# A change to a kernel

A Trainium2 kernel in raw Bass. Each change is traced through the code before it is run; then its result is given, and at the end why.

## The inputs

From the reference program:

~~~python
kernel_name = 'mk_recurrent_d4_jaxref_r8_5c59cd'
~~~

The reference program's inputs, by name, type and shape:

~~~text
L0_attn_resid_pre: float32 [4, 512, 128]
L0_attn_W_Q: float32 [16, 128, 64]
L0_attn_b_Q: float32 [16, 64]
L0_attn_W_K: float32 [16, 128, 64]
L0_attn_b_K: float32 [16, 64]
L0_attn_W_V: float32 [16, 128, 64]
L0_attn_b_V: float32 [16, 64]
L0_attn_W_O: float32 [16, 64, 128]
L0_attn_b_O: float32 [128]
L0_attn_ln1_w: float32 [128]
L0_attn_ln1_b: float32 [128]
L0_attn_ln2_w: float32 [128]
L0_attn_ln2_b: float32 [128]
L0_ffn_Wr: float32 [128, 16]
L0_ffn_br: float32 [16]
L0_ffn_W1: float32 [16, 128, 128]
L0_ffn_b1: float32 [16, 128]
L0_ffn_g1: float32 [16, 128]
L0_ffn_be1: float32 [16, 128]
L0_ffn_W2: float32 [16, 128, 128]
L0_ffn_b2: float32 [16, 128]
L1_attn_Wq: float32 [128, 32]
L1_attn_Wk: float32 [128, 32]
L1_attn_Wvdown: float32 [128, 32]
L1_attn_Wvup: float32 [32, 128]
L1_ffn_router_w: float32 [128, 8]
L1_ffn_router_b: float32 [8]
L1_ffn_expert_w: float32 [8, 128, 128]
L1_ffn_expert_b: float32 [8, 128]
L2_attn_W_in: float32 [512, 128]
L2_attn_conv_w: float32 [256, 1, 3]
L2_attn_conv_b: float32 [256]
L2_attn_W_x: float32 [96, 256]
L2_attn_W_dt: float32 [256, 64]
L2_attn_b_dt: float32 [256]
L2_attn_A_log: float32 [256, 16]
L2_attn_D_param: float32 [256]
L2_attn_W_out: float32 [128, 256]
L2_attn_gamma: float32 [128]
L2_attn_beta: float32 [128]
L2_ffn_rw1: float32 [128, 128]
L2_ffn_rb1: float32 [128]
L2_ffn_rw2: float32 [128, 8]
L2_ffn_rb2: float32 [8]
L2_ffn_we1: float32 [8, 128, 512]
L2_ffn_be1: float32 [8, 512]
L2_ffn_we2: float32 [8, 512, 128]
L2_ffn_be2: float32 [8, 128]
L3_attn_M_init: float32 [128, 128]
L3_attn_eta_w: float32 [128]
L3_attn_eta_b: float32 [1]
L3_attn_alpha_w: float32 [128]
L3_attn_alpha_b: float32 [1]
L3_attn_gate_w: float32 [128]
L3_attn_gate_b: float32 [1]
L3_attn_vg_w1: float32 [128, 128]
L3_attn_vg_w2: float32 [128, 128]
L3_ffn_router_w: float32 [8, 128]
L3_ffn_w_fc: float32 [8, 512, 128]
L3_ffn_w_proj: float32 [8, 128, 512]
L3_ffn_shared_fc: float32 [512, 128]
L3_ffn_shared_proj: float32 [128, 512]
~~~

## The kernel

This version passes the check below. Parts that the changes do not touch are left out, as marked.

~~~python
from contextlib import ExitStack
import concourse.bass as bass
from concourse import mybir
F32 = mybir.dt.float32
F32R = mybir.dt.float32r
U32 = mybir.dt.uint32
I32 = mybir.dt.int32
ALU = mybir.AluOpType
ACT = mybir.ActivationFunctionType
AX = mybir.AxisListType
P = 128
D = 128
B, S = 4, 512
T = S // P
# ... lines 15 to 17 left out
def build(nc, I, out):
    ctx = ExitStack()
    with ctx:
        def sb(name, shape, dt=F32, c=ctx, side="left"):
            return c.enter_context(nc.sbuf_tensor(name, shape, dt, side=side, allow_name_mangling=True))
        def sbr(name, shape, dt=F32, c=None):
            return sb(name, shape, dt, c, "right")
# ... lines 25 to 28 left out
            def link(ins):
                n[0] += 1
                ins.then_inc(chain, 1)
                eng.wait_ge(chain, n[0])
            return link
        PS = ctx.enter_context(nc.psum_tensor("banks", [P, 8, 512], F32))
# ... lines 35 to 38 left out
        causal = sb("causal", [P, 7 * P])
# ... lines 40 to 145 left out
        with ExitStack() as c:
# ... lines 147 to 216 left out
            late = [
# ... lines 218 to 225 left out
            with block:
                @block.sync
                def _(sp):
# ... lines 229 to 236 left out
                    sp.dma_start(xsort.rearrange("(i p) d -> p i d", p=P),
                                 zrow[:, :].unsqueeze(1).to_broadcast([P, 48, D])).then_inc(s_zrow, 16)
                    sp.wait_ge(s_pad, 16 * len(padded))
                @block.scalar
                def _(act):
# ... lines 242 to 247 left out
                    nc.scalar.activation(Aneg[:, :, :], Aneg[:, :, :], ACT.Exp).then_inc(s_alog, 1)
# ... lines 249 to 255 left out
                def _(g):
# ... lines 257 to 267 left out
                    nc.gpsimd.memset(causal[:, :], 1.0).then_inc(s_const, 1)
# ... lines 269 to 353 left out
        def transpose_tiles(pe, bank, src, ready, count=0):
# ... lines 355 to 358 left out
        def mm(o, l, r, start=True, stop=True):
            return nc.tensor.matmul(o, l, r, start=start, stop=stop)
# ... lines 361 to 366 left out
        def end_stage(*more):
            nums = sorted(h.num for h in (*lsems, *more))
# ... lines 369 to 469 left out
        def layer0():
# ... lines 471 to 475 left out
            sc, nm, ex, rc, pn = (lsem(f"a0_{k}") for k in ("scores", "neg_max", "exps", "inv_sums", "probs"))
            trA, trB, ptA, ptB = lsem("a0_trA"), lsem("a0_trB"), lsem("a0_ptA"), lsem("a0_ptB")
            pv, zs, cc, tz = lsem("a0_pv"), lsem("a0_z_stored"), lsem("a0_tail_shares"), lsem("a0_zeroed")
# ... lines 479 to 483 left out
                "tiles_T", "tiles_T_stored", "hidden", "var", "rstd", "normed", "hidden_T", "gelus", "outs", "outs_stored"))
            yst = [lsem(f"f0_stored{i}") for i in range(2)]
# ... lines 486 to 492 stand in the diff
            NS = (2 * B * S + E * (P - 1)) // P
            NF = (NS + 3) // 4
            OFF = [0, 257, 514, 899]
            PW = 1412
            uses = {}
# ... lines 498 to 538 stand in the diff
            first_bank = {("xnt", 0): 4, ("x1t", 0): 5, ("logits", 0): 6}
            with ExitStack() as c:
# ... lines 541 to 546 left out
                QT = sbr("QT", [P, 2, S], c=c)
                KT = sbr("KT", [P, 2, S], c=c)
# ... lines 549 to 557 stand in the diff
                minus = sbr("minus", [P, P], c=c)
# ... lines 559 to 590 left out
                GB = sbr("GB0", [P, 2, 4 * NF], c=c)
# ... lines 592 to 599 left out
                GT = PTS[:, 0, :, :].rearrange("p i (e d) -> p i e d", e=4)
                YO = PTS[:, 1, :, :].rearrange("p i (e d) -> p i e d", e=4)
                YG = V[:, 0, 0:2, :, :]
                YC = V[:, 0, 2, :, :]
                def rep3(ap, n):
# ... lines 605 to 610 stand in the diff
                HB = 3
# ... lines 612 to 615 left out
                numbers = iota[:, 0, 0:E].unsqueeze(1).to_broadcast([P, NT, E])
                with nc.Block() as block:
# ... lines 618 to 632 left out
                    def _(g):
# ... lines 634 to 641 left out
                        nc.gpsimd.tensor_copy(G[64:65, :, :], bO[64:65, :].unsqueeze(1).to_broadcast([1, 2, P])).then_inc(tz, 1)
# ... lines 643 to 652 left out
                        def again(b):
                            for t in range(T):
                                m = b * T + t
                                g.wait_ge(xn, m + 1)
                                if b:
# ... lines 658 to 669 stand in the diff
                        def out_norm(b):
                            g.wait_ge(sn, b + 1)
                            plink(nc.gpsimd.tensor_tensor(MT[:, :, :], MT[:, :, :], ln2w[:, :].unsqueeze(1).to_broadcast([P, T, D]), ALU.mult))
                            plink(nc.gpsimd.tensor_tensor(MT[:, :, :], MT[:, :, :], ln2b[:, :].unsqueeze(1).to_broadcast([P, T, D]), ALU.add))
                            nc.gpsimd.tensor_tensor(SA4[:, b, :, :], SA4[:, b, :, :], MT[:, :, :], ALU.add).then_inc(s_done, 1)
                        def scatter(i):
# ... lines 676 to 678 left out
                            k, m = divmod(i, NT)
                            nc.gpsimd.indirect_dma_start(xsort[:, :], bass.IndirectOffsetOnAxis(SLU[:, i:i + 1], 0),
                                                         XN4[:, m // T, m % T, :], None).then_inc(scat, 16)
# ... lines 682 to 700 stand in the diff
                            plink(nc.gpsimd.tensor_scalar(rs4[:, u % 2, :], mv4[:, u % 2, :, 1], EPS, None, ALU.add))
# ... lines 702 to 712 left out
                    def _(pe):
# ... lines 714 to 718 left out
                        def spare(key):
                            kind, b = key[0], key[1] if len(key) > 1 else 0
                            o = take(key)
                            if kind in "qk":
                                w = WQ if kind == "q" else WK
                                if kind == "q" and b % NP == 0:
                                    pe.wait_ge(m7, uses["x1t", b // NP] + 1)
# ... lines 726 to 734 left out
                            elif kind == "logits":
                                pe.wait_ge(m7, uses["xnt", b] + 1)
# ... lines 737 to 744 left out
                            elif kind == "cc" or kind == "g":
                                if kind == "cc":
                                    pe.wait_ge(cc, NP * (b + 1))
# ... lines 748 to 755 left out
                            elif kind == "o":
                                t = key[2]
                                pe.wait_ge(zs, NP * (b + 1))
# ... lines 759 to 768 left out
                            elif kind == "sel":
                                pe.wait_ge(el, 1)
                                mm(o[:, 0:4 * NF], g1[:, :], OHT[:, :])
# ... lines 772 to 816 stand in the diff
                                pe.wait_ge(gx[g % 3], 16 * (g // 3 + 1))
# ... lines 818 to 824 stand in the diff
                            u = g - 1
# ... lines 826 to 856 left out
                        pe.wait_ge(m7, uses["x1t", 0] + 1)
# ... lines 858 to 865 left out
                        spare(("g", 0))
                        spare(("q", 0))
                        spare(("k", 0))
                        pe.wait_ge(tz, 7)
                        for n in range(NG + LAG):
                            if n >= LAG:
# ... lines 872 to 881 stand in the diff
                        for t in range(T):
                            spare(("o", B - 1, t))
# ... lines 884 to 893 left out
                    def _(act):
                        def spare(key):
                            kind, b = key[0], key[1] if len(key) > 1 else 0
                            if kind not in ("q", "k", "xnt", "x1t", "v"):
                                return
                            act.wait_ge(mp, uses[key] + 1)
                            src = PS[:, bank_of(key), :]
                            if kind == "q":
                                nc.scalar.activation(QT[:, b % 2, :], src, ACT.Identity, bias=bQs[:, b % NP:b % NP + 1],
                                                     scale=0.125).then_inc(m7, 1)
                            elif kind == "k":
                                nc.scalar.activation(KT[:, b % 2, :], src, ACT.Identity,
                                                     bias=bK[:, b % NP:b % NP + 1]).then_inc(m7, 1)
                            elif kind == "xnt":
                                nc.scalar.activation(XNT[:, :], src, ACT.Copy).then_inc(m7, 1)
                            elif kind == "x1t":
                                nc.scalar.activation(X1T[:, b % 2, :], src, ACT.Identity, bias=ln1b[:, :],
                                                     scale=ln1w[:, :]).then_inc(m7, 1)
                            elif kind == "v":
                                t, half = divmod(key[2], 2)
# ... lines 914 to 930 stand in the diff
                                act.wait_ge(tp, g + 1)
                                if g >= 2:
                                    act.wait_ge(hd, g - 1)
                                nc.scalar.activation(XTL[:, g % 2, :], PS[:, g % 2, :], ACT.Identity, bias=ones[:, 0:1]).then_inc(xe, 1)
                            u = g - 3
                            if 0 <= u < NF:
# ... lines 937 to 939 left out
                                for i in range(4):
                                    a = 4 * u + i
                                    last = nc.scalar.activation(GT[:, u % 2, i, :], four(4 + u % 2)[:, i, :], ACT.Gelu,
                                                                bias=GB[:, 1, a:a + 1], scale=GB[:, 0, a:a + 1])
# ... lines 944 to 952 left out
                        spare(("x1t", 0))
                        for i in range(8):
                            t, half = divmod(i, 2)
                            act.wait_ge(vp, i + 1)
                            nc.scalar.activation(V[:, 0, 4 * half:4 * half + 4, t, :],
                                                 PS[:, i % 4, :].rearrange("p (j d) -> p j d", j=4), ACT.Copy).then_inc(vs, 1)
# ... lines 959 to 976 stand in the diff
                        act.wait_ge(trB, NG)
                        act.wait_ge(pv, NG)
# ... lines 979 to 986 left out
                    def _(v):
# ... lines 988 to 1002 left out
                        def tail_sums(b):
                            v.wait_ge(m7, uses["x1t", b] + 1)
# ... lines 1005 to 1009 left out
                        def spare(key):
                            kind, b = key[0], key[1] if len(key) > 1 else 0
                            if kind in ("q", "k", "xnt", "x1t", "v"):
                                return
                            v.wait_ge(mp, uses[key] + 1)
                            o = PS[:, bank_of(key), :]
                            if kind == "logits":
                                nc.vector.tensor_tensor(LG0[:, b * T:(b + 1) * T, :], o[:, 0:64].rearrange("p (t e) -> p t e", e=E),
                                                        br0[:, :].unsqueeze(1).to_broadcast([P, T, E]), ALU.add)
                                nc.vector.tensor_copy(VT[:, :, :], o[:, 64:88].rearrange("p (j a) -> p j a", a=3)).then_inc(m7, 1)
                                v.wait_ge(m7, uses[key] + 1)
                                if b >= 2:
                                    v.wait_ge(mp, uses["cc", b - 2] + 1)
                                nc.vector.tensor_tensor(VTS[:, :, :, :], VT[:, :, :].unsqueeze(3).to_broadcast([P, 8, 3, 16]),
                                                        headsel[:, :, :].unsqueeze(2).to_broadcast([P, 8, 3, 16]),
                                                        ALU.mult).then_inc(vts, 1)
                            elif kind in ("cc", "g"):
                                after = b + 1 if kind == "cc" else b
                                if kind == "cc":
                                    last = nc.vector.tensor_copy(CT[0:48, 0:3, :], o[0:48, 0:3 * P].rearrange("p (t q) -> p t q", t=3))
                                else:
                                    v.wait_ge(tz, 6)
                                if after < B:
                                    last = nc.vector.tensor_copy(G[0:48, after % 2, :], o[0:48, 3 * P:4 * P])
                                last.then_inc(m7, 1)
                            elif kind == "o":
                                t = key[2]
                                nc.vector.tensor_tensor(SA4[:, b, t, :], o[:, 0:P], XN4[:, b, t, :], ALU.add).then_inc(m7, 1)
                            elif kind == "w1":
                                w = W1[:, 4 * b:4 * b + 4, :].rearrange("p e h -> p (e h)")
                                nc.vector.scalar_tensor_tensor(w, o, -1.0 / P, w, ALU.mult, ALU.add).then_inc(m7, 1)
                            elif kind == "rank":
                                nc.vector.tensor_copy(SC0[:, :, :].rearrange("p m e -> p (m e)"), o[:, 0:256])
                                nc.vector.tensor_copy(TOT[:, :, :], o[:, 256:512].rearrange("p (m e) -> p e m", e=E)).then_inc(m7, 1)
                            elif kind == "sel":
                                nc.vector.tensor_copy(GB[:, 0, :], o[:, 0:4 * NF])
                                nc.vector.tensor_copy(GB[:, 1, :], o[:, 64:64 + 4 * NF]).then_inc(m7, 1)
# ... lines 1047 to 1054 left out
                        def out_apply(b):
# ... lines 1056 to 1059 left out
                            for t in range(T):
                                last = nc.vector.tensor_scalar(MT[:, t, :], SA4[:, b, t, :], mv2[:, t, 0:1], rc2[:, t:t + 1],
# ... lines 1062 to 1094 stand in the diff
                                    v.wait_ge(mp, uses["cc", b - 1] + 1)
                                e0 = PR0[:, q % 2, :, P:P + 2 * 385 + 1:385].rearrange("p s t -> p t s")
                                shares = CC[:, 0:240].rearrange("p (t x) -> p t x", x=80)[:, :, 2 * j:2 * j + 2]
                                nc.vector.tensor_tensor(shares, e0, R[:, T * q:T * q + 3, :], ALU.mult).then_inc(cc, 1)
                        def route(part):
# ... lines 1100 to 1128 left out
                            elif part == 7:
                                v.wait_ge(m7, uses["rank",] + 1)
# ... lines 1131 to 1153 left out
                            elif part == 11:
# ... lines 1155 to 1158 left out
                                link(nc.vector.tensor_tensor(TE[:, :, :], places[0:1, 0:4 * NF].unsqueeze(2).to_broadcast([1, 4 * NF, E]),
                                                             CUM[0:1, :].unsqueeze(1).to_broadcast([1, 4 * NF, E]), ALU.is_ge))
                            elif part == 12:
                                link(nc.vector.reduce_sum(TEF[:, :], TE[:, :, :], AX.X))
                                link(nc.vector.tensor_scalar(TEF[:, :], TEF[:, :], float(E - 1), None, ALU.min))
                                link(nc.vector.tensor_tensor(TEP[:, :].rearrange("o (g i) -> o g i", i=4),
                                                             TEF[:, :].rearrange("o (g i) -> o g i", i=4),
# ... lines 1166 to 1173 stand in the diff
                                v.wait_ge(hd, u + 1)
                                for i in range(4):
# ... lines 1176 to 1192 left out
                        for i in range(4):
                            last = nc.vector.memset(radix[:, i:i + 1], float(E ** i))
                        link(last)
                        stats(0)
                        apply(0)
                        tail_sums(0)
# ... lines 1199 to 1231 stand in the diff
                                    route(part)
                            if b == B - 1:
                                for part in PLACE_AT.get(i, ()):
# ... lines 1235 to 1251 left out
        def layer1():
            dv, pl = lsem("a1_dve_steps"), lsem("a1_pool_steps")
            var, rs, xn, xt, xts = (lsem(f"a1_{k}") for k in ("var", "rstd", "xn", "xT", "xT_stored"))
            qk, qks, vp, vs, sc = (lsem(f"a1_{k}") for k in ("qk", "qk_stored", "v", "v_stored", "scores"))
            sm, fi, fd, nm, ex, inv = (lsem(f"a1_{k}") for k in ("masked", "fills", "filled", "neg_max", "exps", "inv_sums"))
            tr, pt, pv, so = (lsem(f"a1_{k}") for k in ("transposes", "pT", "pv", "s_stored"))
# ... lines 1258 to 1263 left out
            with ExitStack() as c:
                XT = sbr("XT1", [P, 2, S], c=c)
                QK = sbr("QK", [P, 2, S], c=c)
                V = sbr("V1", [P, 2, T, D], c=c)
# ... lines 1268 to 1270 left out
                NM = sbr("NM1", [P, T], c=c)
                MX = sbr("MX1", [P, T], c=c)
                L = sbr("L1", [P, 2, T], c=c)
                R = sbr("R1", [P, 2, T], c=c)
# ... lines 1275 to 1279 left out
                with nc.Block() as block:
# ... lines 1281 to 1298 left out
                    def _(pe):
# ... lines 1300 to 1302 left out
                        def queries_keys(j):
                            pe.wait_ge(xts, j + 1)
                            pe.wait_ge(sm, T * j)
                            for i, w in enumerate((wqp, wkp)):
                                mm(PS[:, 6 + i, :], w[:, :], XT[:, j % 2, :]).then_inc(qk, 1)
                        def logits(j):
# ... lines 1309 to 1341 left out
                        def transposes(b, t):
                            n = T * b + t
                            pe.wait_ge(ex, n + 1)
# ... lines 1345 to 1350 left out
                        def values(b, t):
# ... lines 1352 to 1355 left out
                            last.then_inc(pv, 1)
# ... lines 1357 to 1362 left out
                        for j in range(B + 1):
                            b = j - 1
                            front, back, more = j < B, j > 0, j + 1 < B
# ... lines 1366 to 1408 left out
                    def _(act):
# ... lines 1410 to 1414 left out
                        def store_qk(j):
                            if j:
                                act.wait_ge(sc, T * j)
                            for i in range(2):
                                act.wait_ge(qk, 2 * j + i + 1)
                                nc.scalar.activation(QK[:, i, :], PS[:, 6 + i, :], ACT.Copy).then_inc(qks, 1)
                        def router(j):
                            act.wait_ge(shifted, j + 1)
                            nc.scalar.activation(PR[:, :, 0:NE], PR[:, :, 0:NE], ACT.Exp).then_inc(expd, 1)
                        def store_v(j):
                            act.wait_ge(vp, j + 1)
                            if j >= 2:
                                act.wait_ge(pv, T * (j - 1))
                            nc.scalar.activation(V[:, j % 2, :, :].rearrange(flat), PS[:, 0, :], ACT.Copy).then_inc(vs, 1)
                        def exps(j, t):
                            act.wait_ge(nm, T * j + t + 1)
                            nc.scalar.activation(SC[:, j % 2, t, :], SC[:, j % 2, t, :], ACT.Exp, bias=NM[:, t:t + 1],
                                                 accum_out=L[:, j % 2, t:t + 1]).then_inc(ex, 1)
# ... lines 1433 to 1441 left out
                        def store_pt(b, t):
                            n = T * b + t
                            act.wait_ge(tr, n + 1)
                            if n >= 2:
                                act.wait_ge(pv, n - 1)
                            nc.scalar.activation(PT[:, t % 2, :], PS[:, 4 + t % 2, :], ACT.Copy).then_inc(pt, 1)
                        def store_s(b, t):
                            act.wait_ge(pv, T * b + t + 1)
# ... lines 1450 to 1452 left out
                            nc.scalar.activation(SA[:, t, :], PS[:, 4 + t % 2, 0:P], ACT.Copy,
                                                 scale=R[:, b % 2, t:t + 1]).then_inc(so, 1)
# ... lines 1455 to 1467 left out
                        for j in range(B + 1):
                            b = j - 1
                            front, back, more = j < B, j > 0, j + 1 < B
# ... lines 1471 to 1504 left out
                    def _(v):
# ... lines 1506 to 1531 left out
                        def row_max(j, t):
                            n = T * j + t
                            v.wait_ge(fd, n + 1)
                            if n >= T:
                                v.wait_ge(ex, n - T + 1)
                            link(nc.vector.reduce_max(MX[:, t:t + 1], SC[:, j % 2, t, :], AX.X))
                            nc.vector.tensor_scalar(NM[:, t:t + 1], MX[:, t:t + 1], -1.0, None, ALU.mult).then_inc(nm, 1)
# ... lines 1539 to 1546 left out
                        def inverse(b):
                            v.wait_ge(ex, T * b + T)
                            nc.vector.reciprocal(R[:, b % 2, :], L[:, b % 2, :]).then_inc(inv, T)
# ... lines 1550 to 1570 left out
                        for j in range(B + 1):
                            b = j - 1
                            front, back, more = j < B, j > 0, j + 1 < B
# ... lines 1574 to 1614 left out
        def layer2():
# ... lines 1616 to 1621 left out
            bm, ex, scn, hc, ya, yi = (lsem(f"a2_{k}") for k in ("inputs", "decays", "scans", "outs", "y", "y_begun"))
# ... lines 1623 to 1626 left out
            NS, NE = 16, 8
# ... lines 1628 to 1630 left out
            def use(*key):
                uses[key] = len(uses)
# ... lines 1633 to 1655 left out
            with ExitStack() as c:
# ... lines 1657 to 1681 left out
                with nc.Block() as block:
# ... lines 1683 to 1730 left out
                    def _(pe):
                        def spare(key):
                            kind, b = key[0], key[1]
                            i = uses[key]
                            if i:
                                pe.wait_ge(m0, i)
                            o = PS[:, 0, :]
                            xt = XT[:, b % 2, 1:S + 1]
                            if kind == "xnt":
                                for t in range(T):
                                    pe.wait_ge(xn, b * T + t + 1)
                                    last = nc.tensor.transpose(o[:, t * P:(t + 1) * P], XN4[:, b, t, :], ident[:, :])
                            elif kind == "r1":
                                last = mm(o, rw1[:, :], xt)
                            elif kind == "logits":
                                pe.wait_ge(m0, read("r1", b))
                                for t in range(T):
                                    last = mm(o[:, t * NE:(t + 1) * NE], H1[:, t * P:(t + 1) * P], rw2[:, 0:NE])
                            elif kind == "c":
                                m = key[2]
                                if b == 0 and m == 0:
                                    pe.wait_ge(wj, 2)
                                    pe.wait_ge(zd, 1)
                                for j in range(3):
                                    last = mm(o, WJ[:, m, j, :], XT[:, b % 2, j:j + S], start=j == 0, stop=j == 2)
                            elif kind == "dbc":
                                for m in range(2):
                                    last = mm(o[0:96, :], WxT[:, m, :], XM[:, m, :], start=m == 0, stop=m == 1)
                            elif kind == "dt":
                                last = mm(o, WdtT[0:96, key[2], :], DBC)
                            elif kind == "wT":
                                pe.wait_ge(wgs, b + 1)
                                for t in range(T):
                                    last = nc.tensor.transpose(o[0:NE, t * P:(t + 1) * P], WG2[:, b % 2, t, :], ident[:, :])
                            elif kind == "bias":
                                for t in range(T):
                                    last = mm(o[:, t * P:(t + 1) * P], WGT[0:NE, t * P:(t + 1) * P], be2f[0:NE, :])
                            elif kind == "z":
                                last = mm(o, WinT[:, 2 + key[2], :], xt)
                            elif kind == "wo":
                                pe.wait_ge(yz, b + 1)
                                for t in range(T):
                                    for m in range(2):
                                        last = mm(o[:, t * P:(t + 1) * P], ZS[:, m, t * P:(t + 1) * P], WoutT[:, m, :],
                                                  start=m == 0, stop=m == 1)
                            last.then_inc(mp, 1)
# ... lines 1777 to 1843 left out
                    def _(act):
# ... lines 1845 to 1939 left out
                        for k in range(NK):
                            b, n = divmod(k, NS)
                            more = b + 1 < B
# ... lines 1943 to 1982 left out
                    def _(v):
# ... lines 1984 to 2107 left out
                        for k in range(NK):
                            b, n = divmod(k, NS)
                            more = b + 1 < B
# ... lines 2111 to 2198 left out
        def layer3(fcT, pjT):
# ... lines 2200 to 2221 left out
            NC = S // CH
            NT = B * T
            NM = B * NC
            NS = (2 * B * S + E * (P - 1)) // P
            with ExitStack() as c:
# ... lines 2227 to 2252 left out
                NG = (NS + 7) // 8
# ... lines 2254 to 2846 left out
~~~

## The check

Each version is built for the chip and then run in the instruction-level simulator with its race detector on. The run must end, and the outputs must be finite and agree with the reference within bounds. A version can fail by a data race, a semaphore race, a deadlock, NaN or inf, wrong values, a read of memory that it has not written, or a refusal by the build. The simulator fills memory that was never written with NaN and refuses most reads of bytes that still belong to an earlier tile. The race detector takes semaphore waits and drains, with what follows from them, as order. Queue order serves between TensorE's matmuls and transposes, except in the row-tile case below; on another engine it does not order a compute instruction's write after an earlier compute instruction's read, whatever the distance. It also counts as data races, when nothing orders them, two engines on one PSUM bank and 32-partition quadrant, reads included; two matmuls from different row tiles of one tiling mode into one bank and quadrant; and two Pool instructions in which different Q7 cores both read or both write the same 16 partitions, the cores being counted from each operand's start partition. A wait on an engine's compute instruction covers its earlier compute instructions. Most reads of SBUF or PSUM bytes last written under another tensor's name are refused, padding included.

## Change 1, to the kernel above

~~~diff
--- before.py
+++ after.py
@@ -486,7 +486,12 @@
             yg, ad, gt = s_back[0], lsem("f0_added"), lsem("f0_gate")
             wt, wts, wo = (lsem(f"f0_choices_{k}") for k in ("turned", "stored", "biases"))
             NP = 8
-            NG = B * NP * T
+            NR = 3
+            NG = B * NP * NR
+            TILES = ((1, 0), (2,), (3,))
+            SLOT = [257, 0, 0, 0]
+            DONE = (2, 3, 4)
+            BLOCKS = (3, 3, 4)
             LAG = 3
             E = 16
             NT = B * T
@@ -498,41 +503,38 @@
             def use(*key):
                 uses[key] = len(uses)
             use("xnt", 0), use("x1t", 0), use("logits", 0), use("g", 0), use("q", 0), use("k", 0)
-            slot = {}
+            def other(b, u):
+                if b == B - 1:
+                    if u == 0:
+                        return ("rank",)
+                    if u == 1:
+                        return ("cc", b - 1)
+                    if u < 6:
+                        return ("o", b - 1, u - 2)
+                    return ("sel",) if u == 8 else None
+                if u == 0 and b:
+                    return ("cc", b - 1)
+                if u < 5 and b:
+                    return ("o", b - 1, u - 1)
+                if b == 0 and 1 <= u < 5:
+                    return ("w1", u - 1)
+                if u == 5:
+                    return ("xnt", b + 1)
+                if u == 6:
+                    return ("x1t", b + 1)
+                if u == 7:
+                    return ("logits", b + 1)
+                return ("v", b + 1, u - 8) if u >= 8 else None
+            first_of, second_of = {}, {}
             for n in range(NG):
-                b, i = divmod(n, NP * T)
-                q, t = divmod(n, T)
-                if t in (0, 2):
-                    key = ("qk"[t // 2], q + 1) if q + 1 < B * NP else None
-                else:
-                    u = 2 * (i // T) + t // 2
-                    key = None
-                    if b == B - 1:
-                        if u == 0:
-                            key = ("rank",)
-                        elif u == 1:
-                            key = ("cc", b - 1)
-                        elif u < 6:
-                            key = ("o", b - 1, u - 2)
-                        elif u == 8:
-                            key = ("sel",)
-                    elif u == 0 and b:
-                        key = ("cc", b - 1)
-                    elif u < 5 and b:
-                        key = ("o", b - 1, u - 1)
-                    elif b == 0 and 1 <= u < 5:
-                        key = ("w1", u - 1)
-                    elif u == 5:
-                        key = ("xnt", b + 1)
-                    elif u == 6:
-                        key = ("x1t", b + 1)
-                    elif u == 7:
-                        key = ("logits", b + 1)
-                    elif u >= 8:
-                        key = ("v", b + 1, u - 8)
-                if key:
-                    slot[n] = key
-                    use(*key)
+                q, r = divmod(n, NR)
+                b, j = divmod(q, NP)
+                more = q + 1 < B * NP
+                first_of[n] = (("q", q + 1) if more else None, other(b, 2 * j), other(b, 2 * j + 1))[r]
+                second_of[n] = ("k", q + 1) if r == 1 and more else None
+                for key in (first_of[n], second_of[n]):
+                    if key:
+                        use(*key)
             use("cc", B - 1)
             for t in range(T):
                 use("o", B - 1, t)
@@ -549,9 +551,9 @@
                 V = sbr("V", [P, 2, NP, T, P], c=c)
                 PR0 = sbr("PR0", [P, 2, 2, PW], c=c)
                 PTS = sbr("PTS", [P, 2, 2, S], c=c)
-                NM = sbr("NM", [P, NG, 2], c=c)
-                L = sbr("L", [P, NG, 2], c=c)
-                R = sbr("R", [P, NG, 2], c=c)
+                NM = sbr("NM", [P, B * NP * T, 2], c=c)
+                L = sbr("L", [P, B * NP * T, 2], c=c)
+                R = sbr("R", [P, B * NP * T, 2], c=c)
                 CC = sbr("CC", [P, 256], c=c)
                 CT = sbr("CT", [P, T, P], c=c)
                 G = sbr("G", [P, 2, P], c=c)
@@ -605,6 +607,9 @@
                     return ap.unsqueeze(2).to_broadcast([P, NT, n])
                 def bank_of(key):
                     return first_bank.get(key, 7)
+                def exps_done(n):
+                    q, r = divmod(n, NR)
+                    return 2 * (T * q + DONE[r])
                 def ps2(n):
                     b0 = 2 * (n % 2)
                     return PS[:, b0:b0 + 2, :]
@@ -658,12 +663,14 @@
                                     g.wait_ge(mp, uses["x1t", b - 1] + 1)
                                 nc.gpsimd.tensor_scalar(X1[:, t, :], XN4[:, b, t, :], rb[:, m:m + 1], None, ALU.mult).then_inc(x1, 1)
                         def probs(n):
-                            q, t = divmod(n, T)
+                            q, r = divmod(n, NR)
                             g.wait_ge(rc, n + 1)
-                            w = (t + 1) * P
-                            p = PR0[:, q % 2, :, OFF[t]:OFF[t] + w]
-                            nc.gpsimd.tensor_tensor(p, p, R[:, n, :].unsqueeze(2).to_broadcast([P, 2, w]),
-                                                    ALU.mult).then_inc(pn, 1)
+                            for t in TILES[r]:
+                                w = (t + 1) * P
+                                p = PR0[:, q % 2, :, OFF[t]:OFF[t] + w]
+                                last = nc.gpsimd.tensor_tensor(p, p, R[:, T * q + t, :].unsqueeze(2).to_broadcast([P, 2, w]),
+                                                               ALU.mult)
+                            last.then_inc(pn, 1)
                         def out_scale(b):
                             g.wait_ge(var2, b + 1)
                             norm_pool(plink, mv2[:, :, 1], rc2[:, :]).then_inc(rs3, 1)
@@ -682,19 +689,19 @@
                         scales(0)
                         again(0)
                         for n in range(NG):
-                            b, i = divmod(n, NP * T)
+                            b, i = divmod(n, NP * NR)
                             probs(n)
-                            if b < B - 1 and i == 3:
+                            if b < B - 1 and i == 2:
                                 scales(b + 1)
-                            if b < B - 1 and i == 7:
+                            if b < B - 1 and i == 5:
                                 again(b + 1)
-                            late = 3 * (b == B - 1)
-                            if b and i == 11 + late:
+                            late = 2 * (b == B - 1)
+                            if b and i == 9 + late:
                                 out_scale(b - 1)
-                            if b and i == 17 + late:
+                            if b and i == 13 + late:
                                 out_norm(b - 1)
-                            if b == B - 1 and i >= 12:
-                                for k in range(32 * (i - 12) // 20, 32 * (i - 11) // 20):
+                            if b == B - 1 and i >= 9:
+                                for k in range(32 * (i - 9) // 15, 32 * (i - 8) // 15):
                                     scatter(k)
                         def unit_norm(u):
                             g.wait_ge(vr, u + 1)
@@ -772,45 +779,50 @@
                                 last = mm(o[:, 64:64 + 4 * NF], be1[:, :], OHT[:, :])
                             last.then_inc(mp, 1)
                         def scores(n):
-                            q, t = divmod(n, T)
-                            if t == 0:
+                            q, r = divmod(n, NR)
+                            if r == 0:
                                 pe.wait_ge(m7, uses["k", q] + 1)
                             if n >= 2:
-                                pe.wait_ge(ex, 2 * (n - 1))
+                                pe.wait_ge(ex, exps_done(n - 2))
                             else:
                                 pe.wait_ge(vs, 8)
-                            for s in range(2):
-                                head = slice(64 * s, 64 * s + 64)
-                                last = mm(ps2(n)[:, s, 0:(t + 1) * P], QT[head, q % 2, t * P:(t + 1) * P],
-                                          KT[head, q % 2, 0:(t + 1) * P])
+                            for t in TILES[r]:
+                                for s in range(2):
+                                    head = slice(64 * s, 64 * s + 64)
+                                    last = mm(ps2(n)[:, s, SLOT[t]:SLOT[t] + (t + 1) * P], QT[head, q % 2, t * P:(t + 1) * P],
+                                              KT[head, q % 2, 0:(t + 1) * P])
                             last.then_inc(sc, 1)
                         def transposes(n):
-                            q, t = divmod(n, T)
+                            q, r = divmod(n, NR)
                             if n >= 1:
                                 pe.wait_ge(ptA, n)
                                 pe.wait_ge(ptB, n)
                             pe.wait_ge(pn, n + 1)
+                            starts = (OFF[0], OFF[1], OFF[1] + P) if r == 0 else [OFF[r + 1] + k * P for k in range(r + 2)]
                             for s, tr in enumerate((trA, trB)):
-                                for k in range(t + 1):
-                                    a = OFF[t] + k * P
+                                for k, a in enumerate(starts):
                                     last = nc.tensor.transpose(PS[:, 4 + s, k * P:(k + 1) * P],
                                                                PR0[:, q % 2, s, a:a + P], ident[:, :])
                                 last.then_inc(tr, 1)
                         def values(n):
-                            q, t = divmod(n, T)
+                            q, r = divmod(n, NR)
                             b, j = divmod(q, NP)
                             pe.wait_ge(ptA, n + 1)
                             pe.wait_ge(ptB, n + 1)
-                            if t == 0:
+                            if r == 0:
                                 if q:
                                     pe.wait_ge(zs, q)
                                 if j == 0 and b:
                                     pe.wait_ge(m7, uses["v", b, 7] + 1)
-                            for k in range(t + 1):
+                            if r == 0:
+                                parts = ((0, 0, 2 * P, 0), (1, P, 2 * P, 2 * P))
+                            else:
+                                parts = [(k, (r + 1) * P, (r + 2) * P, k * P) for k in range(r + 2)]
+                            for k, lo, hi, a in parts:
                                 for s in range(2):
-                                    last = mm(PS[64 * s:64 * s + 64, 6, t * P:(t + 1) * P],
-                                              V[:, b % 2, j, k, 64 * s:64 * s + 64], PTS[:, n % 2, s, k * P:(k + 1) * P],
-                                              start=k == 0, stop=k == t)
+                                    last = mm(PS[64 * s:64 * s + 64, 6, lo:hi],
+                                              V[:, b % 2, j, k, 64 * s:64 * s + 64], PTS[:, n % 2, s, a:a + hi - lo],
+                                              start=k == 0, stop=k == len(parts) - 1)
                             last.then_inc(pv, 1)
                         def ffn_step(g):
                             if g < NF:
@@ -818,7 +830,7 @@
                                 if g >= 2:
                                     pe.wait_ge(xe, g - 1)
                                 else:
-                                    pe.wait_ge(ex, 2 * NG)
+                                    pe.wait_ge(ex, exps_done(NG - 1))
                                 for i in range(4):
                                     last = nc.tensor.transpose(four(g % 2)[:, i, :], XS[:, g % 3, i, :], ident[:, :])
                                 last.then_inc(tp, 1)
@@ -872,10 +884,12 @@
                                 transposes(n - LAG)
                             if n < NG:
                                 scores(n)
-                                if n in slot:
-                                    spare(slot[n])
+                                if first_of[n]:
+                                    spare(first_of[n])
                             if n >= LAG:
                                 values(n - LAG)
+                            if n < NG and second_of[n]:
+                                spare(second_of[n])
                         ffn_step(0)
                         spare(("cc", B - 1))
                         ffn_step(1)
@@ -914,17 +928,19 @@
                                 nc.scalar.activation(V[:, b % 2, 4 * half:4 * half + 4, t, :],
                                                      src.rearrange("p (j d) -> p j d", j=4), ACT.Copy).then_inc(m7, 1)
                         def exps(n):
-                            q, t = divmod(n, T)
-                            w = (t + 1) * P + (t < T - 1)
-                            act.wait_ge(nm, n + 1)
-                            for s in range(2):
-                                nc.scalar.activation(PR0[:, q % 2, s, OFF[t]:OFF[t] + w], ps2(n)[:, s, 0:w], ACT.Exp,
-                                                     bias=NM[:, n, s:s + 1], accum_out=L[:, n, s:s + 1]).then_inc(ex, 1)
+                            q, r = divmod(n, NR)
+                            for i, t in enumerate(TILES[r]):
+                                m = T * q + t
+                                w = (t + 1) * P + (t < T - 1)
+                                act.wait_ge(nm, T * q + DONE[r] - len(TILES[r]) + i + 1)
+                                for s in range(2):
+                                    nc.scalar.activation(PR0[:, q % 2, s, OFF[t]:OFF[t] + w], ps2(n)[:, s, SLOT[t]:SLOT[t] + w], ACT.Exp,
+                                                         bias=NM[:, m, s:s + 1], accum_out=L[:, m, s:s + 1]).then_inc(ex, 1)
                         def store_pt(m):
                             act.wait_ge(trA, m + 1)
                             if m >= 2:
                                 act.wait_ge(pv, m - 1)
-                            w = (m % T + 1) * P
+                            w = BLOCKS[m % NR] * P
                             nc.scalar.activation(PTS[:, m % 2, 0, 0:w], PS[:, 4, 0:w], ACT.Copy).then_inc(ptA, 1)
                         def ffn_step(g):
                             if g < NF:
@@ -959,18 +975,15 @@
                         spare(("q", 0))
                         spare(("k", 0))
                         for n in range(NG + LAG):
-                            t = n % T
-                            if n >= LAG and t != 0 and t != 3:
+                            if n >= LAG:
                                 store_pt(n - LAG)
-                            if n >= LAG - 1 and t == 3:
-                                store_pt(n + 1 - LAG)
-                            if n in slot:
-                                spare(slot[n])
                             if n < NG:
+                                if first_of[n]:
+                                    spare(first_of[n])
                                 exps(n)
-                            if LAG - 1 <= n < NG + LAG - 1 and t == 2:
-                                store_pt(n + 1 - LAG)
-                            if n == (B - 2) * NP * T + 19:
+                                if second_of[n]:
+                                    spare(second_of[n])
+                            if n == (B - 2) * NP * NR + 14:
                                 act.wait_ge(shifted, 1)
                                 nc.scalar.activation(PRR[:, :, :], PRR[:, :, :], ACT.Exp).then_inc(expd, 1)
                         act.wait_ge(trA, NG)
@@ -1062,33 +1075,44 @@
                                                                ALU.subtract, ALU.mult)
                             last.then_inc(sn, 1)
                         def row_max(n):
-                            t = n % T
+                            q, r = divmod(n, NR)
+                            t = TILES[r][0]
                             more = int(t < T - 1)
                             v.wait_ge(sc, n + 1)
-                            d = ps2(n)[:, :, t * P:(t + 1) * P + more]
-                            link(nc.vector.tensor_tensor(d, d, causal[:, 3 * P:4 * P + more].unsqueeze(1).to_broadcast([P, 2, P + more]), ALU.mult))
-                            nc.vector.tensor_reduce(NM[:, n, :], ps2(n)[:, :, 0:(t + 1) * P + more], AX.X, ALU.max,
-                                                    negate=True).then_inc(nm, 1)
+                            edge = causal[:, 3 * P:4 * P + more].unsqueeze(1)
+                            if r == 0:
+                                d = ps2(n)[:, :, P:P + 2 * (P + 1)].rearrange("p s (t c) -> p s t c", t=2)
+                                link(nc.vector.tensor_tensor(d, d, edge.unsqueeze(1).to_broadcast([P, 2, 2, P + 1]), ALU.mult))
+                            else:
+                                d = ps2(n)[:, :, t * P:(t + 1) * P + more]
+                                link(nc.vector.tensor_tensor(d, d, edge.to_broadcast([P, 2, P + more]), ALU.mult))
+                            for t in TILES[r]:
+                                nc.vector.tensor_reduce(NM[:, T * q + t, :], ps2(n)[:, :, SLOT[t]:SLOT[t] + (t + 1) * P + more], AX.X,
+                                                        ALU.max, negate=True).then_inc(nm, 1)
                         def store_pt(m):
                             v.wait_ge(trB, m + 1)
                             if m >= 2:
                                 v.wait_ge(pv, m - 1)
-                            w = (m % T + 1) * P
+                            w = BLOCKS[m % NR] * P
                             nc.vector.tensor_copy(PTS[:, m % 2, 1, 0:w], PS[:, 5, 0:w]).then_inc(ptB, 1)
                         def z_store(q):
                             b, j = divmod(q, NP)
-                            v.wait_ge(pv, T * (q + 1))
+                            v.wait_ge(pv, NR * (q + 1))
                             nc.vector.tensor_scalar(V[:, b % 2, j, :, :].rearrange("p t d -> p (t d)"), PS[:, 6, :],
                                                     bV[:, j:j + 1], None, ALU.add).then_inc(zs, 1)
                         def row_sum(n):
-                            q, t = divmod(n, T)
+                            q, r = divmod(n, NR)
                             b, j = divmod(q, NP)
-                            v.wait_ge(ex, 2 * n + 2)
-                            if t < T - 1:
-                                link(nc.vector.scalar_tensor_tensor(L[:, n, :], PR0[:, q % 2, :, OFF[t] + (t + 1) * P],
-                                                                    float((T - 1 - t) * P - 1), L[:, n, :], ALU.mult, ALU.add))
-                            nc.vector.reciprocal(R[:, n, :], L[:, n, :]).then_inc(rc, 1)
-                            if t == T - 2:
+                            v.wait_ge(ex, exps_done(n))
+                            if r < 2:
+                                for t in TILES[r]:
+                                    m = T * q + t
+                                    last = nc.vector.scalar_tensor_tensor(L[:, m, :], PR0[:, q % 2, :, OFF[t] + (t + 1) * P],
+                                                                          float((T - 1 - t) * P - 1), L[:, m, :], ALU.mult, ALU.add)
+                                link(last)
+                            ms = slice(T * q, T * q + 2) if r == 0 else slice(T * q + r + 1, T * q + r + 2)
+                            nc.vector.reciprocal(R[:, ms, :], L[:, ms, :]).then_inc(rc, 1)
+                            if r == 1:
                                 v.wait_ge(rc, n + 1)
                                 v.wait_ge(tz, 1)
                                 if j == 0 and b:
@@ -1166,8 +1190,8 @@
                                                              radix[:, :].unsqueeze(1).to_broadcast([1, NF, 4]), ALU.mult))
                                 link(nc.vector.reduce_sum(TEF[:, 0:NF], TEP[:, :].rearrange("o (g i) -> o g i", i=4), AX.X))
                                 nc.vector.tensor_copy(TEI[:, :], TEF[:, 0:NF]).then_inc(el, 1)
-                        ROUTE_AT = {18: (0,), 20: (1,), 21: (2,), 22: (3,), 24: (4,), 25: (5,), 26: (6,)}
-                        PLACE_AT = {3: (7,), 4: (8,), 6: (9,), 7: (10,), 9: (11,), 11: (12,)}
+                        ROUTE_AT = {13: (0,), 15: (1,), 16: (2,), 17: (3,), 18: (4,), 19: (5,), 20: (6,)}
+                        PLACE_AT = {2: (7,), 3: (8,), 4: (9,), 5: (10,), 7: (11,), 8: (12,)}
                         def ffn_step(g):
                             u = g - 1
                             if 0 <= u < NF:
@@ -1199,33 +1223,29 @@
                         spare(("logits", 0))
                         spare(("g", 0))
                         for n in range(NG + LAG):
-                            b, i = divmod(n, NP * T)
-                            if n >= LAG and n % T != 0:
+                            b, i = divmod(n, NP * NR)
+                            if n >= LAG:
                                 store_pt(n - LAG)
-                            if n < NG and n % T == 3:
-                                row_sum(n - 1)
                             if n < NG:
                                 row_max(n)
-                            if n >= LAG - 1 and n % T == 3:
-                                store_pt(n + 1 - LAG)
-                            if n > LAG and (n + 1 - LAG) % T == 0:
-                                z_store((n + 1 - LAG) // T - 1)
-                            if 1 <= n <= NG and n % T != 3:
+                            if n >= LAG + NR - 1 and (n + 1 - LAG) % NR == 0:
+                                z_store((n + 1 - LAG) // NR - 1)
+                            if 1 <= n <= NG:
                                 row_sum(n - 1)
-                            if n in slot:
-                                spare(slot[n])
+                            if n < NG and first_of[n]:
+                                spare(first_of[n])
                             if b < B - 1:
-                                if i == 2:
+                                if i == 1:
                                     stats(b + 1)
-                                if i == 6:
+                                if i == 4:
                                     apply(b + 1)
-                                if i == 14:
+                                if i == 10:
                                     tail_sums(b + 1)
                             if 1 <= b < B:
-                                late = 3 * (b == B - 1)
-                                if i == 10 + late:
+                                late = 2 * (b == B - 1)
+                                if i == 8 + late:
                                     out_stats(b - 1)
-                                if i == 16 + late:
+                                if i == 12 + late:
                                     out_apply(b - 1)
                             if b == B - 2:
                                 for part in ROUTE_AT.get(i, ()):
~~~

### Trace

1. The diff, hunk by hunk.
 - Constants: NR=3, NG=96 (was 128), TILES, SLOT, DONE, BLOCKS.
 - Use order: `slot` is replaced by `first_of`/`second_of` through `other(b, u)`. This sets the order of bank 7 and of `mp`/`m7`.
 - NM, L, R keep 128 rows, now indexed by T*q+t. `exps_done` is new.
 - Pool: `probs` does two tiles for r=0, and helper positions are rescaled.
 - PE: `scores` (banks 0-3), `transposes` (banks 4, 5), `values` (bank 6), the `ffn_step` wait, and the main loop with spare placement.
 - ScalarE: `exps` waits on `nm` per tile; `store_pt` width; loop order.
 - VectorE: `row_max`, `store_pt`, `z_store`, `row_sum`, the ROUTE/PLACE tables, loop order.

2. Layout of group r=0. Tile 1 is written at columns 0..255 and tile 0 at 257..384. The mask view `P:P + 2 * (P + 1)` covers 128..385, split into 128..256 and 257..385. These are the two diagonal blocks, each with its extra column. The extra columns 256 and 385 are not written by `scores`. Were they ever written? The V projection is read from `PS[:, i % 4, :]` over full banks 0-3 before the loop, so they hold data, and causal's edge column treats them as before. The tensor_tensor has three free dimensions [2, 2, 129], as the VTS instruction of the same engine has. The layout holds.

3. Row tiles in `scores`. Head s=0 uses rows 0-63 into bank b0, and s=1 uses rows 64-127 into bank b0+1. Could both reach one bank? `ps2(n)[:, s, ...]` keeps them apart for both tiles. Both matmuls of a bank have start=True on disjoint columns, and neither accumulates, so clearing the bits loses nothing.

4. `nm` and the banks. For n=0, VectorE issues reduce t=1 with `.then_inc(nm, 1)`, then reduce t=0 with `.then_inc(nm, 1)`. Each reduce reads both banks: `ps2(n)[:, :, SLOT[t]:...]` is banks 0 and 1. ScalarE waits `T * q + DONE[r] - len(TILES[r]) + i + 1`. With q=0, r=0 this is 0+2-2+0+1 = 1 for i=0 and 2 for i=1. So the exp of tile 1, s=0, reads bank 0, columns 0..256, once nm reaches 1.

5. Is VectorE's second reduce ordered against that exp? The reduce of t=0 reads bank 0, columns 257..385, on all partitions. Nothing stands between the two reduces, and nm=1 covers only the first. ScalarE does not wait for nm=2 until i=1. VectorE does not wait on `ex` before its second reduce; its first `ex` wait is in `row_sum(0)`, in the next iteration. The two reads of bank 0, every quadrant, are therefore unordered. Disjoint columns do not help: the Trainium skill's PSUM page says ScalarE-read with VectorE-read of one bank and quadrant collides even at different columns. The exp of s=1 on bank 1 also runs under nm ≥ 1 alone. Before the change one reduce fed `nm`, and ScalarE began after it. This is a bank conflict already at n=0, and again at every r=0 group.

6. Bank reuse by PE. `scores(n)` waits `exps_done(n - 2)`. For n=2 that is 2*(0+2)=4, all four activations of group 0. For n=3 it is 2*3=6, through tile 2. The last exp of a group has waited for the last `nm`, so VectorE's reads are covered as well. This is sound.

7. `probs`, `transposes`, `values`. The two Pool multiplies touch PR0 257..512 and 0..127, and the last carries `pn`, which covers the earlier. Both start at partition 0. Transposes of r=0 put t0k0, t1k0, t1k1 in blocks 0, 1, 2. `values` multiplies V block 0 by blocks 0-1 into columns 0..255 with start, then V block 1 by block 2 into 128..255, adding. Clearing bits for the next r leaves the data. BLOCKS 3, 3, 4 match. `row_sum` links its sums before the reciprocal, and `ms` selects rows {0,1}, {2}, {3} of the head pair. The arithmetic is right.

8. The spares on PE. The loop order in an iteration is `transposes(n-LAG)`, `scores(n)`, `spare(first_of[n])`, `values(n-LAG)`, `spare(second_of[n])`. At n=26, q=8, r=2, b=1, j=0. Then `other(1, 1)` returns ("o", 0, 0). That spare does `pe.wait_ge(zs, NP * (b + 1))` with key b=0: zs ≥ 8.

9. Can zs reach 8 there? The eighth increment is z_store(7), which VectorE issues at n=26 ((26+1-3)//3-1 = 7). It waits `pv` ≥ 3*8 = 24. `values(0)` runs at n=3, so after n=25 `values(22)` has made pv=23. The 24th comes from `values(23)`, which PE issues at n=26 after the spare. PE waits for zs=8, VectorE for pv=24, and pv=24 for PE: a cycle. In the earlier version the same key stood at n=35 while values(31) ran at n=34, so it was clear. This is a certain hang, but far later than group 0.

10. Remaining places. The last k(q+1) spare precedes the r=0 scores that wait for it. The cc shares for the last head pair of a batch come from `row_sum` at r=2, before the next batch's cc key at r=1 (at r=2 in the last batch). The router's `shifted` wait moves to i=14, after ROUTE part 0 at i=13; the body of that part is left out.

11. Two faults stand. The first met is in group 0: ScalarE's exp of tile 1 and VectorE's reduce of tile 0 read the same PSUM bank with no order between them, on every schedule. The hang at n=26 follows only later. With the detector on, the forecast is a data race by PSUM bank conflict, with deadlock as the alternative should the race go unreported.

Verdict before the run: it fails with a data race (chance of passing: 2 in 100).

### Result

The version failed with a data race.

~~~text
PsumBankConflict: PSUM bank conflict (core 0): Activation READ(banks) and the earlier DVE READ(banks) both use PSUM bank 0, partitions 0-31, and nothing orders them: the earlier instruction is DVE instruction #42 and engine Activation is only synchronized with DVE instructions through #41.
Prior Instruction I-5747 : DVE TensorReduce out=[dt.float32@NM_395_set:[[256, 128], [1, 2]]] in=[dt.float32@banks_set+257:[[4096, 128], [512, 2], [1, 129]]] op=AluOpType.max axis=AxisListType.X negate=True  update:S[a0_neg_max]++1
Current Instruction I-4707 : ACT Activation wait:S[a0_neg_max]>=1 out=[dt.float32@PR0_393_set+257:[[5648, 128], [1, 257]], dt.float32@L_396_set+2:[[256, 128], [1, 1]]] in=[dt.float32@banks_set:[[4096, 128], [1, 257]], dt.float32@NM_395_set+2:[[256, 128], [1, 1]], 1, 0] func=ActivationFunctionType.Exp  update:S[a0_exps]++1
~~~

## Trying a fix

Step 5 found this fault. DVE #42, I-5747, is the tile 0 reduce at `banks_set+257`; I-4707 is the tile 1 exp under `S[a0_neg_max]>=1`, synchronized only through #41. ScalarE must await the group's whole `nm` count. Steps 8 and 9's cycle also needs `values` before the first spare.

~~~diff
--- before.py
+++ after.py
@@ -885,8 +885,8 @@
                             if n < NG:
                                 scores(n)
-                                if first_of[n]:
-                                    spare(first_of[n])
                             if n >= LAG:
                                 values(n - LAG)
+                            if n < NG and first_of[n]:
+                                spare(first_of[n])
                             if n < NG and second_of[n]:
                                 spare(second_of[n])
@@ -930,8 +930,8 @@
                         def exps(n):
                             q, r = divmod(n, NR)
-                            for i, t in enumerate(TILES[r]):
+                            act.wait_ge(nm, T * q + DONE[r])
+                            for t in TILES[r]:
                                 m = T * q + t
                                 w = (t + 1) * P + (t < T - 1)
-                                act.wait_ge(nm, T * q + DONE[r] - len(TILES[r]) + i + 1)
                                 for s in range(2):
                                     nc.scalar.activation(PR0[:, q % 2, s, OFF[t]:OFF[t] + w], ps2(n)[:, s, SLOT[t]:SLOT[t] + w], ACT.Exp,
~~~

Every exp now follows both reduces of its group; `nm` totals stay 2, 3, 4 per head pair. At n=26 `values(23)` brings `pv` to 24, so `z_store(7)` can raise `zs` to 8 before the o spare needs it. Both store_pt calls precede the spares on their engines, so the move should close no new cycle, and `mp` order is unchanged. What remains is a wait in a left-out line that the rescaled helper positions upset, or a fault after layer 0's first batch. Chance of passing: 77 in 100.

The patched version passed the check.

The pass bears out both hunks together; neither was run alone, and the patched version was not run on a chip. The patch cures the bank conflict with a wait on the group's last count. It rules out the overlap of tile 1's exps with tile 0's reduce, which was the fault itself since both use the same banks, and it places every first spare behind `values`. "also needs `values` before the first spare" is too strong: giving `("o", b - 1, 0)` a later place would also break the cycle. No other printed place calls for mending.

## Why change 1 failed

The deciding rule, that unordered reads by two engines of one bank and 32-partition quadrant conflict even at disjoint columns, stands in the check and on the Trainium skill's PSUM page. In the kernel before the change, one reduce over both banks fed `nm`, and ScalarE waited `n + 1`, so no DVE read of the group was left.

For the second fault the rule is that a wait on an engine's queue must not stand in front of the instruction whose increment it needs, directly or through another engine.

A chip could be harmed by the first: the skill page measured ScalarE-read with VectorE-read as raising `PSUM_COLLISION`, with mostly wrong data for colliding readers. Whether these two overlap in time is not run, though nothing keeps them apart.

The trace in hindsight. Steps 4 and 5 decided it: `nm` = 1 covers only the first of the two reduces.

Step 10 is off in one detail: the shares "come from `row_sum` at r=2". The code has `if r == 1:`; that call is issued in the iteration whose own r is 2. Its conclusion is unaffected.

The second fault, steps 8 and 9, recounts correctly, and the same cycle would recur at n=50 for b=2. At b=3 the key stands at n=76, after `values(71)` at n=74, so it is clear. The hang itself is not run, since the race came first. In the patched version `values(23)` precedes the spare at n=26, and `values(47)` the one at n=50. Step 10's router part rests on left-out lines; the pass shows no fault there.

To carry over. When a group's single PSUM reader is split into several instructions that each increment the semaphore, check that each of them is ordered against the other engine's accesses to the same bank and quadrant, even where the columns are disjoint and both only read. Here that means a wait that covers the last reduce before the first exp. When a loop is shortened, recount which iteration supplies each wait, and on which side of the wait its producer stands.
